# A change to a kernel

A Trainium2 kernel in raw Bass. Each change is traced through the code before it is run; then its result is given, and at the end why.

## The inputs

From the reference program:

~~~python
kernel_name = 'mk_xattn_ffn_d4_seqx_r8_e91ff7'
~~~

The reference program's inputs, by name, type and shape:

~~~text
x: float32 [128, 64, 128]
ctx_1024: float32 [128, 64, 128]
mask_Bx1xSxS2_if1: int32 [128, 1, 64, 64]
mask_Bx1x1xS2_bk0: bool [128, 1, 1, 64]
mask_Bx1xSxS2_ik1: int32 [128, 1, 64, 64]
mask_BxSxS2_ik1: int32 [128, 64, 64]
L0_xattn_W_q: float32 [128, 128]
L0_xattn_b_q: float32 [128]
L0_xattn_W_k: float32 [128, 128]
L0_xattn_b_k: float32 [128]
L0_xattn_W_v: float32 [128, 128]
L0_xattn_b_v: float32 [128]
L0_xattn_W_o: float32 [128, 128]
L0_xattn_b_o: float32 [128]
L0_ffn_gate_w: float32 [128, 8]
L0_ffn_gate_b: float32 [8]
L0_ffn_expert_w: float32 [8, 128, 128]
L0_ffn_expert_b: float32 [8, 128]
L1_xattn_Wq: float32 [128, 128]
L1_xattn_Wk: float32 [128, 128]
L1_xattn_Wv: float32 [128, 128]
L1_xattn_Wo: float32 [128, 128]
L1_xattn_rel_bias: float32 [16, 32]
L1_ffn_gate_w: float32 [2, 128]
L1_ffn_w1: float32 [2, 128, 512]
L1_ffn_b1: float32 [2, 512]
L1_ffn_w2: float32 [2, 512, 128]
L1_ffn_b2: float32 [2, 128]
L1_ffn_sw1: float32 [128, 512]
L1_ffn_sb1: float32 [512]
L1_ffn_sw2: float32 [512, 128]
L1_ffn_sb2: float32 [128]
L2_xattn_Wq: float32 [128, 128]
L2_xattn_bq: float32 [128]
L2_xattn_Wk: float32 [128, 128]
L2_xattn_bk: float32 [128]
L2_xattn_Wv: float32 [128, 128]
L2_xattn_bv: float32 [128]
L2_xattn_Wo: float32 [128, 128]
L2_xattn_bo: float32 [128]
L2_ffn_router_w: float32 [7, 128]
L2_ffn_routing_bias: float32 [7]
L2_ffn_sw1: float32 [352, 128]
L2_ffn_sw2: float32 [128, 352]
L2_ffn_sw3: float32 [352, 128]
L2_ffn_ew1: float32 [7, 352, 128]
L2_ffn_ew2: float32 [7, 128, 352]
L2_ffn_ew3: float32 [7, 352, 128]
L3_xattn_gamma: float32 [128]
L3_xattn_beta: float32 [128]
L3_ffn_Wq: float32 [4, 128, 128]
L3_ffn_bq: float32 [4, 128]
L3_ffn_Wk: float32 [4, 128, 128]
L3_ffn_bk: float32 [4, 128]
L3_ffn_Wv: float32 [4, 128, 128]
L3_ffn_bv: float32 [4, 128]
L3_ffn_Wg1: float32 [128, 128]
L3_ffn_bg1: float32 [128]
L3_ffn_Wg2: float32 [128, 4]
L3_ffn_bg2: float32 [4]
L3_ffn_Wo: float32 [128, 128]
L3_ffn_bo: float32 [128]
~~~

## The kernel

This version passes the check below. Parts that the changes do not touch are left out, as marked.

~~~python
from contextlib import ExitStack
import itertools
import math
import numpy as np
import concourse.bass as bass
from concourse import mybir
ALU = mybir.AluOpType
ACT = mybir.ActivationFunctionType
AX = mybir.AxisListType
F32 = mybir.dt.float32
F32R = mybir.dt.float32r
BF16 = mybir.dt.bfloat16
I32 = mybir.dt.int32
U8 = mybir.dt.uint8
P = 128
S = 64
B2 = 2
H = 16
DH = P // H
RING = 4
EPS = 1e-5
MASKED = -(2.0 ** 100)
def wait(eng, sem, n, last=None):
    if isinstance(n, int):
        if last is not None:
            n = min(n, last)
        if n <= 0:
            return
    eng.wait_ge(sem, n)
# ... lines 30 to 51 left out
    c.nc, c.NT = nc, NT
    c.sb = lambda name, shape, dt=F32: ctx.enter_context(nc.sbuf_tensor(name, shape, dt))
    c.x = c.sb("x_all", [P, NT, P])
    c.stats = c.sb("ln_stats", [P, NT, 6])
    c.rstd = c.sb("ln_rstd", [P, NT])
    c.nmr = c.sb("ln_neg_mean_rstd", [P, NT])
    c.ln_tmp = c.sb("ln_tmp", [P, 3, NT])
    c.ident = c.sb("ident", [P, P])
# ... lines 60 to 63 left out
        block = ctx.enter_context(c.nc.Block())
# ... lines 65 to 84 left out
def load_weights(c, parts, sems):
    with ExitStack() as ctx:
        block = ctx.enter_context(c.nc.Block())
        s_sp, s_act = sems("weights_sp"), sems("weights_act")
        half = (len(parts) + 1) // 2
        @block.sync
        def _(sp):
            for dst, src in parts[:half]:
                sp.dma_start(dst, src).then_inc(s_sp, 16)
            sp.wait_ge(s_sp, 16 * half)
        @block.scalar
        def _(act):
            for dst, src in parts[half:]:
                act.dma_start(dst, src).then_inc(s_act, 16)
            if parts[half:]:
                act.wait_ge(s_act, 16 * (len(parts) - half))
def load_x(c, x_dram, parts, sems, rel=None):
    NT = c.NT
    CH = 8
    with ExitStack() as ctx:
        block = ctx.enter_context(c.nc.Block())
        landed = [sems(f"x_landed{q}") for q in range(NT // CH)]
        stats_made, weights_landed = sems("x_stats_made"), sems("weights_landed")
        if rel:
            table = ctx.enter_context(c.nc.sbuf_tensor("rel_table", [H, 32], F32))
            line = ctx.enter_context(c.nc.sbuf_tensor("rel_line", [H, 2 * S], F32))
            bias = ctx.enter_context(c.nc.sbuf_tensor("rel_bias", [P, H, S], F32))
# ... lines 112 to 118 left out
        def _(sp):
            for q in range(NT // CH):
                sp.dma_start(c.x[:, q * CH:(q + 1) * CH, :],
                             x_dram[q * CH * P:(q + 1) * CH * P, :].rearrange("(t p) d -> p t d", p=P)
                             ).then_inc(landed[q], 16)
        @block.scalar
        def _(act):
            if rel:
                act.dma_start(table[:, :], rel["dram"]).then_inc(loaded, 16)
            for dst, src in parts:
                act.dma_start(dst, src).then_inc(weights_landed, 16)
            if parts:
                act.wait_ge(weights_landed, 16 * len(parts))
        @block.gpsimd
        def _(pool):
            if rel:
# ... lines 135 to 143 left out
                for b in range(B2):
                    pool.dma_start(bias[S * b:S * b + S, :, :],
# ... lines 146 to 148 left out
        def _(dve):
# ... lines 150 to 156 left out
            for q in range(NT // CH):
                dve.wait_ge(landed[q], 16)
                for t in range(q * CH, (q + 1) * CH):
                    dve.bn_stats(c.stats[:, t, :], c.x[:, t, :]).then_inc(stats_made, 1)
            if rel:
                dve.wait_ge(spread, 16 * B2)
                dve.tensor_copy(rel["parts"][0:S, :, :], bias[0:S, :, :]).then_inc(split, 1)
                dve.tensor_copy(high[S:P, :, :], bias[S:P, :, :]).then_inc(split, 1)
                dve.wait_ge(split, 2)
                dve.tensor_tensor(rel["parts"][S:P, :, :], bias[S:P, :, :], high[S:P, :, :], ALU.subtract
# ... lines 167 to 176 stand in the diff
        @block.vector
        def _(dve):
            dve.tensor_tensor(mean, mean_e, mean_o, ALU.add).then_inc(step, 1)
            dve.tensor_tensor(diff, mean_e, mean_o, ALU.subtract).then_inc(step, 1)
            dve.tensor_tensor(var, m2_e, m2_o, ALU.add).then_inc(step, 1)
            dve.wait_ge(step, 3)
            dve.scalar_tensor_tensor(out=diff, in0=diff, scalar=P / 4.0, in1=diff,
# ... lines 184 to 191 stand in the diff
            dve.scalar_tensor_tensor(out=c.nmr[:, :], in0=mean, scalar=-0.5, in1=c.rstd[:, :],
                                     op0=ALU.mult, op1=ALU.mult).then_inc(step, 1)
            dve.wait_ge(step, 7)
        @block.scalar
        def _(act):
            act.wait_ge(var_made, 1)
            act.activation(diff, var, ACT.Sqrt).then_inc(root_made, 1)
def attention(c, name, sems, w, mask=None, key_mask=False, rel=None, scale=1.0, ctxT=None, q_bias=None, k_bias=None,
              v_bias_col=None, out_bias=None, moe=None):
    nc, NT = c.nc, c.NT
    DEPTH = 8
    NE = 4 if moe else 1
    masked = mask is not None
    with ExitStack() as ctx:
        sb = lambda n, shape, dt=F32: ctx.enter_context(nc.sbuf_tensor(f"{name}_{n}", shape, dt))
        pb = lambda n, shape: ctx.enter_context(nc.psum_tensor(f"{name}_{n}", shape, F32))
        sem = lambda n: sems(f"{name}_{n}")
        xhat = sb("xhat", [P, RING, P])
        xT = sb("xT", [P, RING, NE, P])
        ctx_sb = None if moe else sb("ctxT", [P, RING, P])
# ... lines 212 to 216 left out
        less = sb("less_max", [P, 2, H, S])
        PT = sb("probs_T", [P, 2, 8, P])
# ... lines 219 to 222 left out
            M_raw = sb("mask_raw", [P, RING, S], U8 if key_mask else I32)
            Mb = sb("mask_bias", [P, RING, S], BF16)
# ... lines 225 to 228 left out
        psO = pb("O", [P, 512])
        ON, Y = 256, 256
        ctx_loaded = [] if moe else [sem(f"ctx_loaded{r}") for r in range(RING)]
        mask_loaded = [sem(f"mask_loaded{r}") for r in range(RING)] if masked else []
        xhat_made, xT_done, xT_kept = sem("xhat_made"), sem("xT_done"), sem("xT_kept")
# ... lines 234 to 237 left out
        o_done, rden_made, on_made = sem("o_done"), sem("rden_made"), sem("on_made")
        oT_done, oT_kept, y_done = sem("oT_done"), sem("oT_kept"), sem("y_done")
        x_based, x_summed, stats_made, zeroed = sem("x_based"), sem("x_summed"), sem("stats_made"), sem("zeroed")
        def at(i, r, lag):
            u = i - lag
            if not isinstance(u, int) or 0 <= u < NT:
                yield u, (r - lag) % RING
        def turns(u, s, n):
            return (u - s) * (n // RING) + n
        block = ctx.enter_context(nc.Block())
# ... lines 248 to 495 left out
    nc, NT = c.nc, c.NT
    DEPTH = 8
    FILL = 1e-9
    with ExitStack() as ctx:
        sb = lambda n, shape, dt=F32: ctx.enter_context(nc.sbuf_tensor(f"{name}_{n}", shape, dt))
        pb = lambda n, shape: ctx.enter_context(nc.psum_tensor(f"{name}_{n}", shape, F32))
        sem = lambda n: sems(f"{name}_{n}")
        xhat, xT = sb("xhat", [P, RING, P]), sb("xT", [P, RING, P])
        ctx_sb = sb("ctxT", [P, RING, P])
# ... lines 505 to 507 left out
        M_raw = sb("mask_raw", [P, RING, S], I32)
        W = sb("weights", [P, RING, H, S])
        X = sb("X", [P, 2, P])
        psS, psX = pb("S", [P, 4, 512]), pb("psX", [P, B2, 512])
        psTQK, psVY = pb("TQK", [P, 512]), pb("VY", [P, 512])
        Q, K, Y = P, 2 * P, P
        ctx_loaded = [sem(f"ctx_loaded{r}") for r in range(RING)]
        mask_loaded = [sem(f"mask_loaded{r}") for r in range(RING)]
        cleared, xhat_made, xT_done, xT_kept = sem("cleared"), sem("xhat_made"), sem("xT_done"), sem("xT_kept")
# ... lines 517 to 519 left out
        y_done, x_based, x_summed, stats_made = sem("y_done"), sem("x_based"), sem("x_summed"), sem("stats_made")
        def at(i, r, lag):
            u = i - lag
            if not isinstance(u, int) or 0 <= u < NT:
                yield u, (r - lag) % RING
        def turns(u, s):
            return (u - s) * 4 + 16
        block = ctx.enter_context(nc.Block())
        @block.sync
        def _(sp):
            def step(i, r):
                for u, s in at(i, r, 0):
                    wait(sp, qk_done, u - 3)
                    sp.dma_start(ctx_sb[:, s, :], ctxT[:, bass.ds(u * P, P)]).then_inc(ctx_loaded[s], 16)
                    wait(sp, w_made, u - 3)
                    sp.dma_start(M_raw[:, s, :], mask[bass.ds(u * P, P), :]).then_inc(mask_loaded[s], 16)
            run_steps(sp, NT, DEPTH, RING, step)
# ... lines 537 to 663 left out
def split_weights(c, name, parts, sems, whole=()):
# ... lines 665 to 671 left out
        block = ctx.enter_context(nc.Block())
        hi_made, lo_made = sems(name + "_hi"), sems(name + "_lo")
        @block.scalar
        def _(act):
            for t, (shape, _, hi, lo) in zip(staged, parts):
                act.activation(hi, t[tuple(slice(None) for _ in shape)], ACT.Copy).then_inc(hi_made, 1)
        @block.vector
        def _(dve):
            for i, (t, (shape, _, hi, lo)) in enumerate(zip(staged, parts)):
                dve.wait_ge(hi_made, i + 1)
                dve.tensor_tensor(lo, t[tuple(slice(None) for _ in shape)], hi, ALU.subtract).then_inc(lo_made, 1)
            dve.wait_ge(lo_made, len(parts))
# ... lines 684 to 687 left out
GT = 4
# ... lines 689 to 693 left out
        self.xhat = ctx.enter_context(nc.sbuf_tensor(name + "_xhat", [P, 2, GT, P], F32))
# ... lines 695 to 697 left out
        self.xhat_made, self.xT_done = sems(name + "_xhat_made"), sems(name + "_xT_done")
# ... lines 699 to 726 left out
    def at(i, r, lag):
        u = i - lag
        if not isinstance(u, int) or 0 <= u < NG:
            yield u, (r - lag) % 2
    return at
def gate_logits(c, name, sems, gate, bias, E, r=None):
    nc, NT, NG = c.nc, c.NT, c.NT // GT
# ... lines 734 to 741 left out
        block = ctx.enter_context(nc.Block())
        at = steps_of(NG)
        @block.scalar
        def _(act):
            def step(i, r_):
                for u, s in at(i, r_, 0):
                    if not r:
                        wait(act, turned, (u - 1) * GT)
                    for k in range(GT):
                        t = u * GT + k
                        out = r.xhat[:, t, :] if r else xhat[:, s, k, :]
                        act.activation(out, c.x[:, t, :], ACT.Identity, bias=c.nmr[:, bass.ds(t, 1)],
                                       scale=c.rstd[:, bass.ds(t, 1)]).then_inc(normed, 1)
            run_steps(act, NG, 4, 2, step)
# ... lines 756 to 778 left out
            def step(i, r_):
                for u, s in at(i, r_, 1):
                    wait(dve, turned, (u + 1) * GT)
                    wait(dve, l_done, (u - 1) * GT)
                    dve.tensor_copy(xT[:, s, :], psT[:, s, :]).then_inc(kept, 1)
# ... lines 784 to 796 left out
def soft_moe(c, name, sems, ew_hi, ew_lo, eb_blocks, E=8, THRESHOLD=0.1, HALF=4):
    nc, NT, NG = c.nc, c.NT, c.NT // GT
    with ExitStack() as ctx:
        block = ctx.enter_context(nc.Block())
        red = ctx.enter_context(nc.sbuf_tensor(name + "_red", [P, NT], F32))
        less, ex, step = sems(name + "_less"), sems(name + "_exp"), sems(name + "_gates")
# ... lines 803 to 820 left out
        def _(act):
            act.wait_ge(less, 1)
            act.activation(L, L, ACT.Exp).then_inc(ex, 1)
# ... lines 824 to 836 left out
        e_done, summed, stats_made = sems(name + "_e_done"), sems(name + "_summed"), sems(name + "_stats")
        added = sems(name + "_added")
        parts_made, folded, parts_summed = sems(name + "_parts_made"), sems(name + "_folded"), sems(name + "_psummed")
        block = ctx.enter_context(nc.Block())
        at = steps_of(NG)
# ... lines 842 to 958 left out
def routed_relu(c, name, sems, gd, w1, b1, w2, out_bias, HC=4):
    nc, NT, NG = c.nc, c.NT, c.NT // GT
# ... lines 961 to 963 left out
        sb = lambda n, shape, dt=F32: ctx.enter_context(nc.sbuf_tensor(f"{name}_{n}", shape, dt))
        pb = lambda n, shape: ctx.enter_context(nc.psum_tensor(f"{name}_{n}", shape, F32))
        sem = lambda n: sems(f"{name}_{n}")
# ... lines 967 to 970 left out
        psD, psH, psY, psO = pb("D", [P, N4]), pb("H", [P, 2, N4]), pb("Y", [P, 2, N4]), pb("O", [P, N4])
# ... lines 972 to 974 left out
        used, y_done, y_kept, o_done = sem("used"), sem("y_done"), sem("y_kept"), sem("o_done")
        based, summed, stats_made, split0 = sem("based"), sem("summed"), sem("stats"), sem("split0")
        block = ctx.enter_context(nc.Block())
        at = steps_of(NG)
# ... lines 979 to 1050 left out
            def step(i, r):
                for q in range(UNITS):
                    for u, s in at(i, r, 1):
                        n = u * UNITS + q
                        if q % 3:
                            wait(pool, hh_made, n + 1)
                            wait(pool, used, n - 2)
                            pool.tensor_tensor(hl[:, q % 3, :], h[:, q % 3, :], hh[:, q % 3, :], ALU.subtract
                                               ).then_inc(hl_pool, 1)
# ... lines 1060 to 1112 left out
        block = ctx.enter_context(c.nc.Block())
        zero_made, loaded = sems(name + "_zero"), sems(name + "_weights")
        @block.gpsimd
        def _(pool):
            pool.memset(zero[:, :], 0.0).then_inc(zero_made, 1)
        @block.scalar
        def _(act):
            for dst, src in parts:
                act.dma_start(dst, src).then_inc(loaded, 16)
            act.wait_ge(loaded, 16 * len(parts))
        @block.sync
        def _(sp):
            sp.wait_ge(zero_made, 1)
            for g in range(r.groups):
                sp.dma_start(r.sorted_x[g * N4:g * N4 + N4, :].rearrange("(t p) d -> p t d", p=P),
                             zero[:, :].rearrange("p (t d) -> p t d", d=P)).then_inc(r.zeroed, 16)
def route_tokens(c, name, sems, r, E):
    nc, NT = c.nc, c.NT
    NR = r.groups
    MOST = -(-NT * P // N4)
    with ExitStack() as ctx:
        sb = lambda n, shape, dt=F32: ctx.enter_context(nc.sbuf_tensor(f"{name}_{n}", shape, dt))
        sem = lambda n: sems(f"{name}_{n}")
# ... lines 1136 to 1138 left out
        before, one = sb("before", [P, P], BF16), sb("one", [P, P], BF16)
# ... lines 1140 to 1149 left out
        clipped, sig, step, const = sem("clipped"), sem("sigmoid"), sem("route"), sem("const")
        hot_made, counted = sem("hot_made"), sem("counted")
        block = ctx.enter_context(nc.Block())
        L = c.logits[:, :, 0:E]
# ... lines 1154 to 1156 left out
        def _(sp):
            sp.wait_ge(r.zeroed, 16 * NR)
# ... lines 1159 to 1172 left out
        def _(act):
            act.wait_ge(clipped, 1)
            act.activation(L, L, ACT.Sigmoid).then_inc(sig, 1)
        @block.tensor
        def _(pe):
            pe.wait_ge(const, CONSTS)
            pe.matmul(psI[:, 0:2], before[:, :], one[:, 0:2], start=True, stop=True)
            pe.wait_ge(hot_made, 1)
            rhs = hot_bf[:, :, :].rearrange("p t e -> p (t e)")
            pe.matmul(psW[:, :], before[:, :], rhs, start=True, stop=True)
            pe.matmul(psC[:, :], one[:, :], rhs, start=True, stop=True).then_inc(counted, 1)
# ... lines 1184 to 1229 left out
def swiglu(c, name, sems, r, routed, IP):
    nc, NT = c.nc, c.NT
# ... lines 1232 to 1234 left out
    with ExitStack() as ctx:
        f = Front(c, name, ctx, sems)
        sb = lambda n, shape, dt=F32: ctx.enter_context(nc.sbuf_tensor(f"{name}_{n}", shape, dt))
        pb = lambda n, shape: ctx.enter_context(nc.psum_tensor(f"{name}_{n}", shape, F32))
        sem = lambda n: sems(f"{name}_{n}")
# ... lines 1240 to 1243 left out
        psA, psG, psY, psO = pb("A", [P, 2, N4]), pb("G", [P, 2, N4]), pb("Y", [P, 2, N4]), pb("O", [P, N4])
        a_done, a_kept, h_made = sem("a_done"), sem("a_kept"), sem("h_made")
        hh_made, hl_made, used = sem("hh_made"), sem("hl_made"), sem("used")
        y_kept, o_done, o_kept = sem("y_kept"), sem("o_done"), sem("o_kept")
# ... lines 1248 to 1258 left out
        block = ctx.enter_context(nc.Block())
        at = steps_of(NG)
# ... lines 1261 to 1305 left out
        def _(pe):
# ... lines 1307 to 1317 left out
            def step(i, r_):
                for q in range(IC):
# ... lines 1320 to 1337 left out
                    if q == 1:
                        for u, s in at(i, r_, 1):
# ... lines 1340 to 1344 left out
                            for k in range(GT):
                                mm = pe.transpose(f.psT[:, P * k:P * k + P], f.xhat[:, s, k, :], c.ident[:, :])
                            mm.then_inc(f.xT_done, 1)
                for u, s in at(i, r_, 3):
                    wait(pe, y_kept, u + 1)
                    wait(pe, o_kept, u if routed else u * GT)
                    for k in range(GT):
                        mm = pe.transpose(psO[:, P * k:P * k + P], yT[:, s, P * k:P * k + P], c.ident[:, :])
# ... lines 1353 to 1390 left out
        def _(dve):
            def weights_lo(s, part):
                dve.tensor_tensor(wl[:, s, part], w[:, s, part], wh[:, s, part], ALU.subtract).then_inc(w_lo, 1)
# ... lines 1394 to 1397 left out
            def hidden_lo(u, s, q):
# ... lines 1399 to 1401 left out
                dve.tensor_tensor(hl[:, z, :], h[:, z, :], hh[:, z, :], ALU.subtract).then_inc(hl_made, 1)
            def step(i, r_):
# ... lines 1404 to 1407 left out
                for q in range(IC):
                    for u, s in at(i, r_, 2):
# ... lines 1410 to 1412 left out
                        dve.tensor_tensor(h[:, z, :], psG[:, z, :], act_sb[:, z, :], ALU.mult).then_inc(h_made, 1)
                        if q and not routed:
                            hidden_lo(u, s, q - 1)
                    if q == 0 and not routed:
                        for u, s in at(i, r_, 3):
                            hidden_lo(u, s, IC - 1)
                        for u, s in at(i, r_, 0):
                            f.vector_norm(dve, u, s)
                    if q == 1:
                        for u, s in at(i, r_, 1):
# ... lines 1423 to 1426 left out
                                weights_lo(s, W2)
                for u, s in at(i, r_, 3):
                    wait(dve, o_done, u + 1)
                    if routed:
                        wait(dve, y_stored[s], (u - s) * 8)
                        dve.tensor_copy(y_out[:, s].rearrange("p t d -> p (t d)"), psO[:, :]).then_inc(o_kept, 1)
                    else:
                        for k in range(GT):
                            t = u * GT + k
                            dve.scalar_tensor_tensor(out=c.x[:, t, :], in0=psO[:, P * k:P * k + P],
# ... lines 1437 to 1527 stand in the diff
                        for b in range(B2):
                            half = slice(S * b, S * b + S)
# ... lines 1530 to 1595 stand in the diff
            block = ctx.enter_context(nc.Block())
# ... lines 1597 to 1608 stand in the diff
                    pool.tensor_tensor(o4, o4, gamma.unsqueeze(1).broadcast_to([P, GT, P]), ALU.mult
                                       ).then_inc(scaled, 1)
# ... lines 1611 to 1617 stand in the diff
                    dve.wait_ge(summed, u + 1)
                    for k in range(GT):
                        dve.bn_stats(c.stats[:, u * GT + k, :], c.x[:, u * GT + k, :]).then_inc(stats2, 1)
                dve.wait_ge(stats2, NT)
def mixture_gates(c, name, sems, wg1, bg1, wg2, bg2, bias_w, scratch, moe, scale, E=4, TOP_K=2):
    nc, NT = c.nc, c.NT
    NB = B2 * NT
    with ExitStack() as ctx:
        sb = lambda n, shape, dt=F32: ctx.enter_context(nc.sbuf_tensor(f"{name}_{n}", shape, dt))
        pb = lambda n, shape: ctx.enter_context(nc.psum_tensor(f"{name}_{n}", shape, F32))
        sem = lambda n: sems(f"{name}_{n}")
# ... lines 1629 to 1631 left out
        rows, pooled, hidden = sb("pooled_rows", [P, P]), sb("pooled", [P, NB]), sb("hidden", [P, NB])
        lg, red, rank = sb("lg", [NB, E]), sb("red", [NB, 1]), sb("rank", [NB, E])
        pair, tie, w, wT = sb("pair", [NB, E, E]), sb("tie", [NB, E, E]), sb("w", [NB, E]), sb("wT", [E, NB])
        earlier = sb("earlier", [NB, E, E])
        psP, psH, psL, psW, psB = (pb("P", [P, 512]), pb("Hd", [P, 512]), pb("L", [P, 512]), pb("W", [P, 512]),
# ... lines 1637 to 1642 left out
        block = ctx.enter_context(nc.Block())
        @block.gpsimd
        def _(pool):
            run = chain(pool, const)
            pool.memset(mean_rstd[:, :], 0.0).then_inc(cleared, 1)
            pool.memset(every[:, :], 1.0).then_inc(cleared, 1)
            for b in range(B2):
                for half in range(B2):
                    run(pool.memset(mean_of[S * half:S * half + S, b:b + 1], 1.0 / S if half == b else 0.0))
            for e in range(E):
                for j in range(E):
                    run(pool.memset(earlier[:, e, j:j + 1], 1.0 if j < e else 0.0))
# ... lines 1655 to 1691 left out
        def _(pe):
# ... lines 1693 to 1697 left out
            for t in range(NT):
                q = t % 4
                mm = pe.matmul(psP[32 * q:32 * q + 32, 0:P], mean_rstd[:, 32 * t:32 * t + 32], c.x[:, t, :],
# ... lines 1701 to 1716 left out
        def _(act):
            act.wait_ge(pooled_done, 1)
            act.activation(rows[:, :], psP[:, 0:P], ACT.Copy).then_inc(rows_kept, 1)
            act.wait_ge(turned, 1)
            act.activation(pooled[:, :].rearrange("p (k q b) -> p q k b", q=4, b=B2),
                           psW[:, 0:P].rearrange("p (q k b) -> p q k b", q=4, b=B2), ACT.Copy).then_inc(act_done, 1)
            act.wait_ge(pe_done, 1)
            act.activation(hidden[:, :], psH[:, 0:NB], ACT.Relu, bias=bg1).then_inc(act_done, 1)
            act.wait_ge(exp_in, 1)
            act.activation(lg[:, :], lg[:, :], ACT.Exp).then_inc(act_done, 1)
        @block.sync
        def _(sp):
            sp.wait_ge(w_made, 1)
            sp.dma_start(scratch[0:NB, :], w[:, :]).then_inc(written, 16)
            sp.wait_ge(written, 16)
            sp.dma_start(moe["w_rep"][:, :, :, :],
                         bass.AP(scratch.tensor, 0, [[0, P], [B2 * E, NT], [E, B2], [1, E]])).then_inc(spread, 16)
            sp.wait_ge(spread, 16)
def store_x(c, out, sems):
    NT = c.NT
    with ExitStack() as ctx:
        block = ctx.enter_context(c.nc.Block())
        stored = sems("x_stored")
        @block.sync
        def _(sp):
            CH = 8
            for q in range(NT // CH):
                sp.dma_start(out[q * CH * P:(q + 1) * CH * P, :].rearrange("(t p) d -> p t d", p=P),
                             c.x[:, q * CH:(q + 1) * CH, :]).then_inc(stored, 16)
            sp.wait_ge(stored, 16 * (NT // CH))
# ... lines 1747 to 1750 left out
def program(nc, a, out, NT, stages):
    with ExitStack() as outer:
        c = Core()
        in_use = []
        def sems(name):
            in_use.append(nc.alloc_semaphore(name=name))
            return in_use[-1]
        def free_semaphores():
            nc.all_engine_barrier()
            nc.clear_and_free_semaphores(in_use)
            nc.all_engine_barrier()
            in_use.clear()
# ... lines 1763 to 1768 left out
            def sb(n, shape, dt=F32):
                return ctx.enter_context(nc.sbuf_tensor(f"{name}_w_{n}", shape, dt))
# ... lines 1771 to 1780 left out
                def _(dve):
                    dve.tensor_scalar(dst, src, SC, None, ALU.mult).then_inc(done, 1)
                    dve.wait_ge(done, 1)
# ... lines 1784 to 1789 left out
            def sb(n, shape, dt=F32):
                return c.sb(f"{name}_w_{n}", shape, dt)
# ... lines 1792 to 1803 left out
        if "L1a" in stages:
            sb, take, parts = early("L1a")
            w = projections(take, "L1_xattn_W{}")
            rel = {"flip": sb("flip", [P, P], F32R), "parts": sb("rel_parts", [P, H, S], F32R),
                   "dram": a["L1_xattn_rel_bias"],
                   "scratch": nc.dram_tensor("rel_scratch", [H, 2 * S], F32, kind="Internal").ap()}
# ... lines 1810 to 1860 left out
                    def _(pool):
                        pool.memset(eb[:, :, :], 0.0).then_inc(cleared, 1)
                        pool.wait_ge(cleared, 1)
# ... lines 1864 to 1877 left out
        if "L1f" in stages:
            free_semaphores()
            ctx, sb, take, parts = stage("L1f")
            with ctx:
                HID = a["L1_ffn_w1"].shape[2]
                HC = HID // P
# ... lines 1884 to 1888 left out
                for q in range(U):
                    bias = a["L1_ffn_b1"][q // HC - 1] if q >= HC else a["L1_ffn_sb1"]
# ... lines 1891 to 1904 left out
                with ExitStack() as pctx:
# ... lines 1906 to 1909 left out
                    def _(dve):
                        run = chain(dve, done)
                        run(dve.tensor_tensor(ob[0][:, :], ob[0][:, :], ob[1][:, :], ALU.add))
                        run(dve.tensor_tensor(ob[0][:, :], ob[0][:, :], ob[2][:, :], ALU.add))
                        run(dve.tensor_tensor(gd[:, :], g[:, 1:2], g[:, 0:1], ALU.subtract))
                        run(dve.tensor_copy(gdh[:, :], gd[:, 0:1].broadcast_to([P, P])))
                        run(dve.tensor_tensor(gdl[:, :], gd[:, 0:1].broadcast_to([P, P]), gdh[:, :], ALU.subtract))
                layernorm_scales(c, "L1f", sems)
                routed_relu(c, "L1f", sems, (gdh[:, :], gdl[:, :]), (w1h, w1l), b1, (w2h, w2l), ob[0][:, :], HC)
        if "L2a" in stages:
            free_semaphores()
            w, bq, bk, bv, bo, bqs = L2a_set
            scaled("L2a", bqs[:, :], bq[:, :])
            layernorm_scales(c, "L2a", sems)
            linear_attention(c, "L2a", sems, w, a["mask2_T"], SC, a["ctx_T"], bqs[:, :], bk[:, :], bv[:, :],
                             bo[:, :])
        if "L2f" in stages:
            free_semaphores()
            ctx, sb, take, parts = stage("L2f")
            with ctx:
# ... lines 1930 to 1936 left out
                r.expert_w, r.shared_w = a["L2_ffn_w"], a["L2_ffn_w"][E * P:(E + 1) * P, :]
                r.sorted_x = nc.dram_tensor("sorted_x", [r.groups * N4, P], F32, kind="Internal").ap()
                r.sorted_y = nc.dram_tensor("sorted_y", [r.groups * N4, P], F32, kind="Internal").ap()
                r.xhat = sb("xhat_all", [P, NT, P])
                r.place, r.weight_row = sb("place", [P, NT], I32), sb("weight_row", [P, r.groups], I32)
                r.w_routed, r.w_shared = sb("w_routed", [P, NT]), sb("w_shared", [P, NT])
                r.zeroed = sems("L2f_zeroed")
                clear_sorted(c, "L2f_clear", sems, r, sb("zero", [P, N4]), parts)
                layernorm_scales(c, "L2f", sems)
                gate_logits(c, "L2f_gate", sems, gw[:, :], rb[:, :], E, r)
# ... lines 1947 to 1959 stand in the diff
            layernorm_scales(c, "L3f", sems)
            mixture_gates(c, "L3f_gate", sems, wg1[:, :], bg1[:, :], wg2[:, :], bg2[0:B2 * NT, :], bias_w,
                          nc.dram_tensor("gate_scratch", [P, a["L3_ffn_Wq"].shape[0]], F32, kind="Internal").ap(), moe, SC)
            attention(c, "L3f", sems, w, moe=moe, scale=SC, out_bias=bo[:, :])
        store_x(c, out, sems)
def layout(inp):
    T = np.ascontiguousarray
    d = {}
    d["x"] = inp["x"].reshape(-1, P)
    d["ctx"] = inp["ctx_1024"].reshape(-1, P)
    d["ctx_T"] = T(d["ctx"].T)
# ... lines 1971 to 1973 left out
    d["mask3"] = inp["mask_BxSxS2_ik1"].reshape(-1, S)
# ... lines 1975 to 1981 left out
    I = inp["L2_ffn_sw1"].shape[0]
    IC = -(-I // P)
    rows = []
    for w1, w3, w2 in [*zip(inp["L2_ffn_ew1"], inp["L2_ffn_ew3"], inp["L2_ffn_ew2"]),
# ... lines 1986 to 1988 left out
        rows.append(np.concatenate([*up, down], axis=1))
    d["L2_ffn_w"] = np.concatenate(rows, axis=0)
# ... lines 1991 to 2003 left out
~~~

## The check

Each version is built for the chip and then run in the instruction-level simulator with its race detector on. The run must end, and the outputs must be finite and agree with the reference within bounds. A version can fail by a data race, a semaphore race, a deadlock, NaN or inf, wrong values, a read of memory that it has not written, or a refusal by the build. The simulator fills memory that was never written with NaN and refuses most reads of bytes that still belong to an earlier tile.

## Change 1, to the kernel above

~~~diff
--- before.py
+++ after.py
@@ -167,10 +167,11 @@
                                   ).then_inc(split, 1)
                 dve.wait_ge(split, 3)
             dve.wait_ge(stats_made, NT)
-def layernorm_scales(c, name, sems):
+def layernorm_scales(c, name, sems, den=None):
     with ExitStack() as ctx:
         block = ctx.enter_context(c.nc.Block())
         step, var_made, root_made = sems(name + "_ln"), sems(name + "_var"), sems(name + "_root")
+        eps_made = None if den is None else sems(name + "_eps")
         st = c.stats
         mean_e, m2_e, mean_o, m2_o = st[:, :, 1], st[:, :, 2], st[:, :, 4], st[:, :, 5]
         mean, diff, var = c.ln_tmp[:, 0, :], c.ln_tmp[:, 1, :], c.ln_tmp[:, 2, :]
@@ -184,8 +185,17 @@
                                      op0=ALU.mult, op1=ALU.mult).then_inc(step, 1)
             dve.wait_ge(step, 4)
             dve.tensor_tensor(var, var, diff, ALU.add).then_inc(step, 1)
-            dve.wait_ge(step, 5)
-            dve.tensor_scalar(var, var, 1.0 / P, EPS, ALU.mult, ALU.add).then_inc(var_made, 1)
+            if den is None:
+                dve.wait_ge(step, 5)
+                dve.tensor_scalar(var, var, 1.0 / P, EPS, ALU.mult, ALU.add).then_inc(var_made, 1)
+            else:
+                dve.scalar_tensor_tensor(out=c.rstd[:, :], in0=den, scalar=EPS, in1=den, op0=ALU.mult, op1=ALU.mult
+                                         ).then_inc(eps_made, 1)
+                dve.wait_ge(step, 5)
+                dve.wait_ge(eps_made, 1)
+                dve.scalar_tensor_tensor(out=var, in0=var, scalar=1.0 / P, in1=c.rstd[:, :], op0=ALU.mult,
+                                         op1=ALU.add).then_inc(var_made, 1)
+                dve.wait_ge(var_made, 1)
             dve.wait_ge(root_made, 1)
             dve.reciprocal(c.rstd[:, :], diff).then_inc(step, 1)
             dve.wait_ge(step, 6)
@@ -1437,91 +1447,85 @@
                                                      scalar=r.w_shared[:, bass.ds(t, 1)], in1=c.x[:, t, :],
                                                      op0=ALU.mult, op1=ALU.add).then_inc(o_kept, 1)
             run_steps(dve, NG, 4, 2, step)
-def add_routed(c, name, sems, r):
+def gather_attention(c, name, sems, r, ctx_dram, ctxT, mask, gamma, beta, scale):
     nc, NT = c.nc, c.NT
-    BATCH = 8
-    with ExitStack() as ctx:
-        gathered = [sems(f"{name}_gathered{q}") for q in range(NT // BATCH)]
-        summed, stats_made = sems(name + "_summed"), sems(name + "_stats")
-        block = ctx.enter_context(nc.Block())
-        @block.gpsimd
-        def _(pool):
-            for t in range(NT):
-                pool.indirect_dma_start(r.xhat[:, t, :], None, r.sorted_y,
-                                        bass.IndirectOffsetOnAxis(ap=r.place[:, t:t + 1], axis=0)
-                                        ).then_inc(gathered[t // BATCH], 16)
-        @block.vector
-        def _(dve):
-            for q in range(NT // BATCH):
-                dve.wait_ge(gathered[q], 16 * BATCH)
-                for t in range(q * BATCH, (q + 1) * BATCH):
-                    dve.scalar_tensor_tensor(out=c.x[:, t, :], in0=r.xhat[:, t, :], scalar=r.w_routed[:, t:t + 1],
-                                             in1=c.x[:, t, :], op0=ALU.mult, op1=ALU.add).then_inc(summed, 1)
-                dve.wait_ge(summed, (q + 1) * BATCH)
-                for t in range(q * BATCH, (q + 1) * BATCH):
-                    dve.bn_stats(c.stats[:, t, :], c.x[:, t, :]).then_inc(stats_made, 1)
-            dve.wait_ge(stats_made, NT)
-def context_attention(c, name, sems, ctx_dram, ctxT, mask, gamma, beta, scale):
-    nc, NT = c.nc, c.NT
-    DEPTH = 8
+    DEPTH, GR = 16, 8
     with ExitStack() as octx:
-        o_all = octx.enter_context(nc.sbuf_tensor(name + "_o_all", [P, NT, P], F32))
+        o_all = octx.enter_context(nc.sbuf_tensor(name + "_o_all", [P, NT, P + 1], F32))
         with ExitStack() as ctx:
             sb = lambda n, shape, dt=F32: ctx.enter_context(nc.sbuf_tensor(f"{name}_{n}", shape, dt))
             pb = lambda n, shape: ctx.enter_context(nc.psum_tensor(f"{name}_{n}", shape, F32))
             sem = lambda n: sems(f"{name}_{n}")
             xhat, xT = sb("xhat", [P, RING, P]), sb("xT", [P, RING, P])
-            kT, v = sb("ctxT", [P, RING, P]), sb("ctx", [P, RING, P])
-            m_raw, mb = sb("mask_raw", [P, RING, S], I32), sb("mask_bias", [P, RING, S])
+            kT, v = sb("ctxT", [P, RING, P]), sb("ctx", [S, RING, B2, P + 1])
+            m_raw, mb = sb("mask_raw", [P, GR, S], I32), sb("mask_bias", [P, GR, S])
             sc, less = sb("scores", [P, RING, S]), sb("less_max", [P, RING])
-            pr, prT = sb("probs", [P, RING, P]), sb("probs_T", [P, RING, P])
-            den, inv = sb("den", [P, RING]), sb("inv_den", [P, RING])
+            pr, prT = sb("probs", [P, RING, S]), sb("probs_T", [S, RING, P])
+            xs, tmp, root = sb("x_stats", [P, GR, 6]), sb("x_tmp", [P, 3, GR]), sb("x_root", [P, GR])
             psX, psS, psP, psO = (pb("X", [P, 2, 512]), pb("S", [P, 2, 512]), pb("P", [P, 2, 512]),
                                   pb("O", [P, 2, 512]))
-            k_loaded = [sem(f"ctxT_loaded{r}") for r in range(RING)]
-            v_loaded = [sem(f"ctx_loaded{r}") for r in range(RING)]
-            m_loaded = [sem(f"mask_loaded{r}") for r in range(RING)]
-            zeroed, xhat_made, xT_done, xT_kept = sem("zeroed"), sem("xhat_made"), sem("xT_done"), sem("xT_kept")
+            k_loaded = [sem(f"ctxT_loaded{q}") for q in range(RING)]
+            v_loaded = [sem(f"ctx_loaded{q}") for q in range(RING)]
+            m_loaded, ones_made, gathered = sem("mask_loaded"), sem("ones_made"), sem("gathered")
+            x_summed, x_stats, x_step = sem("x_summed"), sem("x_stats"), sem("x_step")
+            var_made, root_made, scales_made = sem("var_made"), sem("root_made"), sem("scales_made")
+            xhat_made, xT_done, xT_kept = sem("xhat_made"), sem("xT_done"), sem("xT_kept")
             mb_made, s_done, scored, max_made = sem("mb_made"), sem("s_done"), sem("scored"), sem("max_made")
             p_made, pT_done, pT_kept, o_done = sem("p_made"), sem("pT_done"), sem("pT_kept"), sem("o_done")
-            den_made, o_kept, stats_made = sem("den_made"), sem("o_kept"), sem("stats")
+            o_kept, o_stats = sem("o_kept"), sem("o_stats")
             block = ctx.enter_context(nc.Block())
-            def at(i, r, lag):
+            def at(i, r_, lag):
                 u = i - lag
                 if not isinstance(u, int) or 0 <= u < NT:
-                    yield u, (r - lag) % RING
+                    yield u, (r_ - lag) % RING, (r_ - lag) % GR
             def turns(u, s):
                 return (u - s) * 4 + 16
+            def group(u, g, n):
+                return (u - g) * (n // GR) + n
             @block.sync
             def _(sp):
-                def step(i, r):
-                    for u, s in at(i, r, 0):
-                        rows = bass.ds(u * P, P)
+                def step(i, r_):
+                    for u, s, g in at(i, r_, 3):
+                        if g == 0:
+                            wait(sp, mb_made, group(u, g, 8) - 8)
+                            sp.dma_start(m_raw[:, :, :], mask[bass.ds(u * P, GR * P), :].rearrange(
+                                "(t p) k -> p t k", p=P)).then_inc(m_loaded, 16)
+                    for u, s, g in at(i, r_, 7):
                         wait(sp, s_done, u - 3)
-                        sp.dma_start(kT[:, s, :], ctxT[:, rows]).then_inc(k_loaded[s], 16)
-                        wait(sp, mb_made, u - 3)
-                        sp.dma_start(m_raw[:, s, :], mask[rows, :]).then_inc(m_loaded[s], 16)
-                    for u, s in at(i, r, 3):
+                        sp.dma_start(kT[:, s, :], ctxT[:, bass.ds(u * P, P)]).then_inc(k_loaded[s], 16)
+                    for u, s, g in at(i, r_, 10):
                         wait(sp, o_done, u - 3)
-                        sp.dma_start(v[:, s, :], ctx_dram[bass.ds(u * P, P), :]).then_inc(v_loaded[s], 16)
-                run_steps(sp, NT, DEPTH, RING, step)
+                        sp.dma_start(v[:, s, :, 0:P], ctx_dram[bass.ds(u * P, P), :].rearrange(
+                            "(b t) d -> t b d", b=B2)).then_inc(v_loaded[s], 16)
+                run_steps(sp, NT, DEPTH, GR, step)
             @block.gpsimd
             def _(pool):
-                pool.memset(pr[:, :, :], 0.0).then_inc(zeroed, 1)
+                pool.memset(v[:, :, :, P:P + 1], 1.0).then_inc(ones_made, 1)
+                for t in range(NT):
+                    if t % GR == 0 and t:
+                        pool.wait_ge(gathered, 16 * t)
+                    pool.indirect_dma_start(r.xhat[:, t, :], None, r.sorted_y,
+                                            bass.IndirectOffsetOnAxis(ap=r.place[:, t:t + 1], axis=0)
+                                            ).then_inc(gathered, 16)
             @block.tensor
             def _(pe):
-                def step(i, r):
-                    for u, s in at(i, r, 6):
+                pe.wait_ge(ones_made, 1)
+                def step(i, r_):
+                    for u, s, g in at(i, r_, 14):
                         wait(pe, pT_kept, u + 1)
                         wait(pe, v_loaded[s], turns(u, s))
                         wait(pe, o_kept, u - 1)
-                        pe.matmul(psO[:, s % 2, 0:P], prT[:, s, :], v[:, s, :], start=True, stop=True
-                                  ).then_inc(o_done, 1)
-                    for u, s in at(i, r, 4):
+                        wait(pe, o_stats, u - 1)
+                    for u, s, g in at(i, r_, 13):
                         wait(pe, p_made, u + 1)
                         wait(pe, pT_kept, u - 1)
-                        pe.transpose(psP[:, s % 2, 0:P], pr[:, s, :], c.ident[:, :]).then_inc(pT_done, 1)
-                    for u, s in at(i, r, 2):
+                    for u, s, g in at(i, r_, 10):
+                        wait(pe, xhat_made, u + 1)
+                        wait(pe, xT_kept, u - 1)
+                        pe.transpose(psX[:, s % 2, 0:P], xhat[:, s, :], c.ident[:, :]).then_inc(xT_done, 1)
+                    for u, s, g in at(i, r_, 13):
+                        pe.transpose(psP[0:S, s % 2, 0:P], pr[:, s, :], c.ident[:, :]).then_inc(pT_done, 1)
+                    for u, s, g in at(i, r_, 11):
                         wait(pe, k_loaded[s], turns(u, s))
                         wait(pe, xT_kept, u + 1)
                         wait(pe, scored, u - 1)
@@ -1530,66 +1534,103 @@
                             mm = pe.matmul(psS[half, s % 2, 0:S], xT[:, s, half], kT[:, s, half],
                                            start=True, stop=True, skip_group_check=True)
                         mm.then_inc(s_done, 1)
-                    for u, s in at(i, r, 1):
-                        wait(pe, xhat_made, u + 1)
-                        wait(pe, xT_kept, u - 1)
-                        pe.transpose(psX[:, s % 2, 0:P], xhat[:, s, :], c.ident[:, :]).then_inc(xT_done, 1)
-                run_steps(pe, NT, DEPTH, RING, step)
+                    for u, s, g in at(i, r_, 14):
+                        for b in range(B2):
+                            half = slice(S * b, S * b + S)
+                            mm = pe.matmul(psO[half, s % 2, 0:P + 1], prT[:, s, half], v[:, s, b, :],
+                                           start=True, stop=True, skip_group_check=True)
+                        mm.then_inc(o_done, 1)
+                run_steps(pe, NT, DEPTH, GR, step)
             @block.scalar
             def _(act):
-                act.wait_ge(zeroed, 1)
-                def step(i, r):
-                    for u, s in at(i, r, 4):
-                        wait(act, pT_done, u + 1)
-                        wait(act, o_done, u - 3)
-                        act.activation(prT[:, s, :], psP[:, s % 2, 0:P], ACT.Copy).then_inc(pT_kept, 1)
-                    for u, s in at(i, r, 3):
+                def step(i, r_):
+                    for u, s, g in at(i, r_, 12):
                         wait(act, max_made, u + 1)
                         wait(act, pT_done, u - 3)
-                        wait(act, den_made, u - 3)
-                        for b in range(B2):
-                            half = slice(S * b, S * b + S)
-                            last = act.activation(pr[half, s, half], sc[half, s, :], ACT.Exp,
-                                                  bias=less[half, s:s + 1], accum_out=den[half, s:s + 1])
-                        last.then_inc(p_made, 1)
-                    for u, s in at(i, r, 1):
+                        act.activation(pr[:, s, :], sc[:, s, :], ACT.Exp, bias=less[:, s:s + 1]).then_inc(p_made, 1)
+                    for u, s, g in at(i, r_, 10):
                         wait(act, xT_done, u + 1)
                         wait(act, s_done, u - 3)
                         act.activation(xT[:, s, :], psX[:, s % 2, 0:P], ACT.Copy).then_inc(xT_kept, 1)
-                run_steps(act, NT, DEPTH, RING, step)
+                    for u, s, g in at(i, r_, 13):
+                        wait(act, pT_done, u + 1)
+                        wait(act, o_done, u - 3)
+                        act.activation(prT[:, s, :], psP[0:S, s % 2, 0:P], ACT.Copy).then_inc(pT_kept, 1)
+                    for u, s, g in at(i, r_, 15):
+                        wait(act, o_done, u + 1)
+                        act.activation(o_all[:, u, :], psO[:, s % 2, 0:P + 1], ACT.Copy).then_inc(o_kept, 1)
+                    for u, s, g in at(i, r_, 9):
+                        wait(act, scales_made, group(u, g, 8))
+                        wait(act, xT_done, u - 3)
+                        act.activation(xhat[:, s, :], c.x[:, u, :], ACT.Identity, bias=c.nmr[:, bass.ds(u, 1)],
+                                       scale=c.rstd[:, bass.ds(u, 1)]).then_inc(xhat_made, 1)
+                    for u, s, g in at(i, r_, 7):
+                        if g == 0:
+                            wait(act, var_made, group(u, g, 8))
+                            act.activation(root[:, :], tmp[:, 2, :], ACT.Sqrt).then_inc(root_made, 8)
+                run_steps(act, NT, DEPTH, GR, step)
             @block.vector
             def _(dve):
-                def step(i, r):
-                    for u, s in at(i, r, 7):
-                        wait(dve, o_done, u + 1)
-                        wait(dve, den_made, u + 1)
-                        dve.tensor_scalar(o_all[:, u, :], psO[:, s % 2, 0:P], inv[:, s:s + 1], None, ALU.mult
-                                          ).then_inc(o_kept, 1)
-                        wait(dve, o_kept, u + 1)
-                        dve.bn_stats(c.stats[:, u, :], o_all[:, u, :]).then_inc(stats_made, 1)
-                    for u, s in at(i, r, 2):
+                mean, diff, var = tmp[:, 0, :], tmp[:, 1, :], tmp[:, 2, :]
+                def step(i, r_):
+                    for u, s, g in at(i, r_, 8):
+                        if g == 0:
+                            n = group(u, g, 8)
+                            rstd, nmr = c.rstd[:, bass.ds(u, GR)], c.nmr[:, bass.ds(u, GR)]
+                            wait(dve, root_made, n)
+                            dve.reciprocal(rstd, root[:, :]).then_inc(x_step, 3)
+                            wait(dve, x_step, n)
+                            dve.scalar_tensor_tensor(out=nmr, in0=mean, scalar=-0.5, in1=rstd,
+                                                     op0=ALU.mult, op1=ALU.mult).then_inc(scales_made, 8)
+                    for u, s, g in at(i, r_, 11):
                         wait(dve, s_done, u + 1)
                         wait(dve, p_made, u - 3)
-                        wait(dve, mb_made, u + 1)
+                        wait(dve, mb_made, group(u, g, 8))
                         dve.scalar_tensor_tensor(out=sc[:, s, :], in0=psS[:, s % 2, 0:S], scalar=scale,
-                                                 in1=mb[:, s, :], op0=ALU.mult, op1=ALU.add).then_inc(scored, 1)
-                    for u, s in at(i, r, 0):
-                        wait(dve, xT_done, u - 3)
-                        dve.tensor_scalar(xhat[:, s, :], c.x[:, u, :], c.rstd[:, bass.ds(u, 1)],
-                                          c.nmr[:, bass.ds(u, 1)], ALU.mult, ALU.add).then_inc(xhat_made, 1)
-                        wait(dve, m_loaded[s], turns(u, s))
-                        dve.tensor_scalar(mb[:, s, :], m_raw[:, s, :], 0.0, MASKED, ALU.is_equal, ALU.mult
-                                          ).then_inc(mb_made, 1)
-                    for u, s in at(i, r, 2):
+                                                 in1=mb[:, g, :], op0=ALU.mult, op1=ALU.add).then_inc(scored, 1)
+                    for u, s, g in at(i, r_, 0):
+                        wait(dve, gathered, group(u, g, 16 * GR))
+                        dve.scalar_tensor_tensor(out=c.x[:, u, :], in0=r.xhat[:, u, :],
+                                                 scalar=r.w_routed[:, bass.ds(u, 1)], in1=c.x[:, u, :],
+                                                 op0=ALU.mult, op1=ALU.add).then_inc(x_summed, 1)
+                    for u, s, g in at(i, r_, 0):
+                        wait(dve, x_summed, u + 1)
+                        if g == 0:
+                            wait(dve, x_step, group(u, g, 8) - 8)
+                    for u, s, g in at(i, r_, 11):
                         wait(dve, scored, u + 1)
                         dve.tensor_reduce(less[:, s:s + 1], sc[:, s, :], AX.X, ALU.max, negate=True
                                           ).then_inc(max_made, 1)
-                    for u, s in at(i, r, 4):
-                        wait(dve, p_made, u + 1)
-                        dve.reciprocal(inv[:, s:s + 1], den[:, s:s + 1]).then_inc(den_made, 1)
-                run_steps(dve, NT, DEPTH, RING, step)
-                dve.wait_ge(stats_made, NT)
-        layernorm_scales(c, name + "_o", sems)
+                    for u, s, g in at(i, r_, 10):
+                        if g == 0:
+                            wait(dve, m_loaded, group(u, g, 16))
+                            wait(dve, scored, u)
+                            dve.tensor_scalar(mb[:, :, :], m_raw[:, :, :], 0.0, MASKED, ALU.is_equal, ALU.mult
+                                              ).then_inc(mb_made, 8)
+                    for u, s, g in at(i, r_, 0):
+                        dve.bn_stats(xs[:, g, :], c.x[:, u, :]).then_inc(x_stats, 1)
+                    for u, s, g in at(i, r_, 15):
+                        wait(dve, o_done, u + 1)
+                        dve.bn_stats(c.stats[:, u, :], psO[:, s % 2, 0:P]).then_inc(o_stats, 1)
+                    for u, s, g in at(i, r_, 7):
+                        if g == 0:
+                            n = group(u, g, 8)
+                            mean_e, m2_e, mean_o, m2_o = xs[:, :, 1], xs[:, :, 2], xs[:, :, 4], xs[:, :, 5]
+                            wait(dve, x_stats, u + GR)
+                            wait(dve, scales_made, n - 8)
+                            dve.tensor_tensor(diff, mean_e, mean_o, ALU.subtract).then_inc(x_step, 1)
+                            dve.tensor_tensor(var, m2_e, m2_o, ALU.add).then_inc(x_step, 1)
+                            dve.tensor_tensor(mean, mean_e, mean_o, ALU.add).then_inc(x_step, 1)
+                            wait(dve, x_step, n - 5)
+                            dve.scalar_tensor_tensor(out=diff, in0=diff, scalar=P / 4.0, in1=diff,
+                                                     op0=ALU.mult, op1=ALU.mult).then_inc(x_step, 1)
+                            wait(dve, x_step, n - 4)
+                            dve.tensor_tensor(var, var, diff, ALU.add).then_inc(x_step, 1)
+                            wait(dve, x_step, n - 3)
+                            dve.tensor_scalar(var, var, 1.0 / P, EPS, ALU.mult, ALU.add).then_inc(var_made, 8)
+                run_steps(dve, NT, DEPTH, GR, step)
+                dve.wait_ge(o_stats, NT)
+        layernorm_scales(c, name + "_o", sems, o_all[:, :, P])
         with ExitStack() as ctx:
             normed, scaled, summed = sems(name + "_normed"), sems(name + "_scaled"), sems(name + "_summed")
             based, stats2 = sems(name + "_based"), sems(name + "_stats2")
@@ -1597,12 +1638,12 @@
             @block.scalar
             def _(act):
                 with act.Fori(0, NT) as t:
-                    act.activation(o_all[:, t, :], o_all[:, t, :], ACT.Identity, bias=c.nmr[:, bass.ds(t, 1)],
+                    act.activation(o_all[:, t, 0:P], o_all[:, t, 0:P], ACT.Identity, bias=c.nmr[:, bass.ds(t, 1)],
                                    scale=c.rstd[:, bass.ds(t, 1)]).then_inc(normed, 1)
             @block.gpsimd
             def _(pool):
                 with pool.Fori(0, NT // GT) as u:
-                    o4 = o_all[:, bass.ds(u * GT, GT), :]
+                    o4 = o_all[:, bass.ds(u * GT, GT), 0:P]
                     x4 = c.x[:, bass.ds(u * GT, GT), :]
                     pool.tensor_tensor(x4, x4, beta.unsqueeze(1).broadcast_to([P, GT, P]), ALU.add)
                     pool.wait_ge(normed, (u + 1) * GT)
@@ -1611,7 +1652,7 @@
             @block.vector
             def _(dve):
                 with dve.Fori(0, NT // GT) as u:
-                    o4 = o_all[:, bass.ds(u * GT, GT), :]
+                    o4 = o_all[:, bass.ds(u * GT, GT), 0:P]
                     x4 = c.x[:, bass.ds(u * GT, GT), :]
                     dve.wait_ge(scaled, u + 1)
                     dve.tensor_tensor(x4, x4, o4, ALU.add).then_inc(summed, 1)
@@ -1947,13 +1988,10 @@
                 route_tokens(c, "L2f_route", sems, r, E)
                 swiglu(c, "L2f_shared", sems, r, False, IP)
                 swiglu(c, "L2f_routed", sems, r, True, IP)
-                add_routed(c, "L2f_add", sems, r)
-        if "L3a" in stages:
-            free_semaphores()
-            gamma, beta = L3a_set
-            layernorm_scales(c, "L3a", sems)
-            context_attention(c, "L3a", sems, a["ctx"], a["ctx_T"], a["mask3"], gamma[:, :], beta[:, :],
-                              P ** -0.5)
+                free_semaphores()
+                gamma, beta = L3a_set
+                gather_attention(c, "L3a", sems, r, a["ctx"], a["ctx_T"], a["mask3"], gamma[:, :], beta[:, :],
+                                 P ** -0.5)
         if "L3f" in stages:
             free_semaphores()
             w, bo, wg1, wg2, bg1, bg2, bias_w, moe = L3f_set
~~~

### Trace

**Step 1. Inventory.**
- `layernorm_scales` gains `den`. With it, a new op writes `c.rstd` under `eps_made`, and `var` is formed from `c.rstd`.
- `add_routed` and `context_attention` go. `gather_attention` merges them, with DEPTH 16 and group size GR = 8.
- `o_all` is [P, NT, 129] and `v` is [64, 4, 2, 129] with a ones column. `pr` is [P, 4, 64] and `prT` is [64, 4, P]. Masks come eight tiles at a time. `den`, `inv` and `zeroed` go.
- PSUM stays at psX, psS, psP, psO, two banks each: eight banks.
- New semaphores include `gathered`, `x_step`, `var_made`, `root_made`, `scales_made` and `o_stats`.
- The tail block slices `o_all[..., 0:P]`. The call moves inside the L2f context after `free_semaphores()`.

**Step 2. Epsilon algebra.** `o_all` now holds the unnormalised sum N, with y = N/den. Its normalised form is (N - mean) / sqrt(var + EPS·den²). The code writes `c.rstd = den*EPS*den` and `var = var/P + c.rstd`. `eps_made` and `step` 5 are awaited before the read, and `var_made` and `root_made` before `reciprocal` overwrites `c.rstd`. The arithmetic and the order agree.

**Step 3. Shapes on the PE.** `pe.transpose(psP[0:S, ...], pr[:, s, :], ident)` takes [128,64] to [64,128]. The O matmul has K = 64 on partitions 0-63, M = 64 and N = 129. It writes partitions 0-63, then 64-127. These are one row tile and two column tiles, in different quadrants of the bank, so the second start clears no bit of the first. `v[t,b,:]` is context row u·128+64b+t, which matches the batch half of the queries. Column 128 sums the probabilities. Is it ever unwritten? Pool memsets it, DMA touches only `0:P`, and `pe.wait_ge(ones_made, 1)` closes that. `pr` is now fully written by Exp, so losing its zeroing costs nothing.

**Step 4. Gather.** For t = 8, Pool waits for 128 before issuing more, so DVE's `group(u,g,128)` (128 for u = 0..7, 256 for u = 8..15) can be met only by its own group's DMAs. No later DMA can fill a count. The Trainium skill's page on DMA warns of that sharing; here the wait at each group boundary answers it.

**Step 5. Statistics chain.** `x_step` for group 0: three ops give 3 (wait n-5 = 3), diff gives 4 (wait n-4), var gives 5 (wait n-3), and reciprocal adds 3 for 8 (wait n). Group 1 starts from 8 with n = 16, and its waits are 11, 12, 13, 16. At i = 7 DVE has made `bn_stats` of tile 7 earlier in the step, so `x_stats >= 8` is met. At i = 8 the reciprocal comes first in the step, then `x_step >= 8` frees `xs`. `mean` is overwritten only after `scales_made >= n-8`. ACT rewrites `root` after `var_made`, which follows that same wait. Last leader u = 56: `ds(56, 8)` ends at 64. NT = 64 follows from the pooled rearrange in `mixture_gates`. The chain holds.

**Step 6. Groups on the mask.** SP at leader 8 waits `mb_made >= 8` before replacing `m_raw`. DVE waits `m_loaded` (8·2+16 = 32) and `scored >= 8` before replacing `mb`. At i = 18, lag 11 scores tile 7 earlier in the DVE step, so the wait is met on the same engine. The count is sound.

**Step 7. Ring slots.** `xhat` is protected by `xT_done u-3`, `xT` and `kT` by `s_done u-3`, `sc` and `less` by `p_made u-3`, `pr` by `pT_done u-3`, `prT` and `v` by `o_done u-3`. Tile 4 waits for count 1, which is tile 0. The two-bank PSUM buffers wait on consumers with `u - 1`: tile 2 waits for 1. For psO both readers are awaited, `o_kept` and `o_stats`, before the matmuls.

**Step 8. Deadlock?** In step i, PE needs ACT only through step i-1 (pT of tile i-14, p of i-13, xhat of i-10, xT of i-11). ACT needs PE of step i and DVE of i-1, except `var_made` at lag 7, which is DVE of step i. DVE needs PE of step i and `root_made` of ACT step i-1. SP at lag 10 needs `o_done` of tile i-14, made in PE step i from an older load. PE step i needs neither that load nor the kT load of lag 7. No cycle exists in the prologue, at a middle trip or in the drain, given that the left-out `run_steps` passes r = i mod 8.

**Step 9. Both readers of psO.** ACT copies `psO[:, s % 2, 0:P + 1]` and DVE runs `bn_stats` on `psO[:, s % 2, 0:P]`, each after `o_done >= u+1` only. Nothing orders these two reads. The Trainium skill's page on PSUM says reads by ScalarE and VectorE of one bank and quadrant at once collide on hardware. Neither changes bytes, so this is no conventional data race. It is one only if the detector counts read against read by bank. The printed lines do not decide that, so the risk stays open.

**Step 10. End of the main block.** DVE ends with `wait_ge(o_stats, NT)`. ACT's last two `o_all` copies (`o_kept` 63 and 64) are awaited by no line, while the next block's DVE reads `o_all[:, :, P]`. Does the block end order them? Blocks here already hand data across engines with no semaphore, such as `scaled` on DVE feeding later work. An all-engine barrier is described as drain plus wait, and a drain waits for the engine to go idle. If the block exit is that barrier, the copies have landed; its code is not printed.

**Step 11. Moved call.** `r.xhat`, `r.place` and `r.w_routed` stay allocated inside the L2f context. `r.zeroed` is released, but its wait lies in `route_tokens`, already past. Space: x 32 KiB, `r.xhat` 32 KiB and `o_all` 32.25 KiB, plus about 20 KiB of rings and the persistent weights. The total cannot be fully formed, but the named parts are far below 208 KiB. Increments of 3 and 8 on compute instructions are unusual; the skill's summary says compute semaphores go by 1, and no printed line shows the builder rejecting more.

**Step 12. Weighing.** Counts, slots, algebra and shapes close. What remains is the unordered read pair on psO, the tail of `o_kept` and the larger increments. The riskiest new access is DVE's read of `o_all[:, :, P]`, closed by the barrier at block end if it drains. The forecast is a pass, with a bank conflict on psO as the main alternative.

Verdict before the run: it passes the check (chance of passing: 66 in 100).

### Result

The version failed with a data race.

~~~text
PsumBankConflict: PSUM bank conflict (core 0): DVE READ(L3a_O) and the earlier Activation READ(L3a_O) both use PSUM bank 6, partitions 0-31, and nothing orders them: the earlier instruction is Activation instruction #2609 and engine DVE is only synchronized with Activation instructions through #2605.
Prior Instruction I-17002 : ACT Activation wait:S[L3a_o_done]>=1 out=[dt.float32@L3a_o_all_set:[[8256, 128], [1, 129]]] in=[dt.float32@L3a_O_set:[[1024, 128], [1, 129]], 0, 1, 0] func=ActivationFunctionType.Copy  update:S[L3a_o_kept]++1
Current Instruction I-17694 : DVE BNStats wait:S[L3a_o_done]>=1 out=[dt.float32@ln_stats_set:[[384, 128], [1, 6]]] in=[dt.float32@L3a_O_set:[[1024, 128], [1, 128]]]  update:S[L3a_o_stats]++1
~~~

## Trying a fix

Step 9 already found this fault. Activation #2609 (I-17002) and DVE `BNStats` (I-17694) read `L3a_O`, bank 6, partitions 0-31, both after `o_done` 1. The repair makes `bn_stats` wait for `o_kept`. psX, psS and psP each have one reading engine.

~~~diff
--- before.py
+++ after.py
@@ -1612,4 +1612,5 @@
                     for u, s, g in at(i, r_, 15):
                         wait(dve, o_done, u + 1)
+                        wait(dve, o_kept, u + 1)
                         dve.bn_stats(c.stats[:, u, :], psO[:, s % 2, 0:P]).then_inc(o_stats, 1)
                     for u, s, g in at(i, r_, 7):
~~~

Count u+1 of `o_kept` is tile u's copy, and ACT's next read of that bank follows a matmul that waited `o_stats`. ACT reaches lag 15 needing only PE of step i and DVE of step i-1, and its `var_made` wait comes later, so no cycle arises. DVE's final wait now also covers the last `o_all` copies. The remaining risk is a later fault hidden by this one, such as a numeric bound. Chance of passing: 86 in 100.

The patched version passed the check.

The run confirms that ordering DVE's `bn_stats` behind ACT's copy clears the reported conflict, with nothing further found by the check; the patched version was not run on a chip. The try's claim that no cycle arises also rests on `run_steps`, whose lines are left out; the passing run bears it out. The patch cures the fault and keeps the whole change. It gives up the overlap of these two reads of one tile, which the PSUM rule forbids. The order could instead be set on ACT, by a wait for `o_stats` before its copy, but that was not run.

## Why change 1 failed

The deciding rule comes from the Trainium skill's PSUM page, and the race detector agrees: two different engines on one bank and quadrant must be ordered, reads against reads included. Before the change DVE alone read `psO`, and its `bn_stats` took `o_all` from SBUF.

A chip would be harmed whenever the two reads overlap: the page reports an error status and mostly wrong data for colliding readers. Both wait for the same semaphore and neither waits for the other, so overlap is possible (not run).

The trace in hindsight. Step 9 found the exact pair and cited the rule, then left it open with "Neither changes bytes" and "The printed lines do not decide that". It treated a read pair that changes no bytes as outside the conventional data race, and left open whether the detector counts it; the result shows that it does. Step 12 then ranked this certain missing order below a pass.

Step 10's example, the helper called as `scaled("L2a", bqs[:, :], bq[:, :])`, is weaker than its use there: by the printed lines that appear to be its body (the `def` line is left out), its DVE waits for `done` before the block ends, so it hands over a finished write and says nothing of a copy still in flight. Its worry about the last two `o_all` copies was not what the message reports. The patched version lacks that gap, since DVE now waits for every `o_kept` count before its final `o_stats` wait.

To carry over. When a change gives one PSUM bank and quadrant a second reader on another engine, even at other columns, check that the waits order the two readers against each other, not just each against the matmuls before and after. A shared wait on the matmul's semaphore can release both at once.
